# A change to a kernel

A Trainium2 kernel in Tile for eight cores. Each change is traced through the code before it is run; then its result is given, and at the end why.

## The inputs

From the reference program:

~~~python
kernel_name = 'mk_adj_resnorm_d2_adj_r2_9cea06'
~~~

The reference program's inputs, by name, type and shape, before any split over the cores:

~~~text
x: bfloat16 [4096, 128]
adj: bfloat16 [4096, 4096]
L0_gnn_W1: bfloat16 [128, 128]
L0_gnn_b1: bfloat16 [128]
L0_gnn_W2: bfloat16 [128, 128]
L0_gnn_b2: bfloat16 [128]
L1_gnn_W1: bfloat16 [128, 128]
L1_gnn_b1: bfloat16 [128]
L1_gnn_W2: bfloat16 [128, 128]
L1_gnn_b2: bfloat16 [128]
~~~

## The kernel

This version passes the check below.

~~~python
from concourse import mybir, bass
F32 = mybir.dt.float32
BF = mybir.dt.bfloat16
F16 = mybir.dt.float16
I32 = mybir.dt.int32
U32 = mybir.dt.uint32
ACTF = mybir.ActivationFunctionType
ALU = mybir.AluOpType
AX = mybir.AxisListType
BETA = 2.0 ** -10
def input_shard_spec():
    s = (("core_a", "core_b", "hbm"), None)
    return {"x": s, "adj": s}
def kernel(tc, ins, outs):
    nc = tc.nc
    out = outs[0]
    te, ve, se, ge = nc.tensor, nc.vector, nc.scalar, nc.gpsimd
    with tc.sbuf_pool(name="sb", bufs=1) as sb, tc.psum_pool(name="ps", bufs=1) as pp, tc.tile_pool(
        name="dr", bufs=1, space=bass.MemoryType.DRAM
    ) as dr:
        A = sb.tile([128, 3, 4096], BF, name="A")
        AT = sb.tile([128, 8, 4, 512], BF, name="AT")
        xs = sb.tile([128, 4, 128], BF, name="xs")
        wts = {k: sb.tile([128, 128], BF, name=k) for k in ("L0_gnn_W1", "L0_gnn_W2", "L1_gnn_W1", "L1_gnn_W2")}
        Y1 = sb.tile([128, 4, 8, 128], F16, name="Y1")
        Z = sb.tile([128, 4, 8, 128], F16, name="Z")
        R = sb.tile([128, 8, 4, 128], BF, name="R")
        Y2 = sb.tile([128, 4, 8, 129], BF, name="Y2")
        X1 = sb.tile([128, 4, 8, 128], BF, name="X1")
        H2 = sb.tile([128, 4, 8, 128], BF, name="H2")
        FIN = sb.tile([128, 8, 4, 128], BF, name="FIN")
        T = dr.tile([4096, 128], BF, name="T")
        K = [sb.tile([128, 4, 1024], F32, name="K%d" % i) for i in range(2)]
        with tc.collective(
            replica_groups=[list(range(8))],
            shared_outs=[Y1[:], Z[:], R[:], Y2[:], X1[:], H2[:], FIN[:], T[:]],
            sems=29,
        ) as cc, tc.manual_schedule():
            sems = list(cc.sems)
            def bcast(dst, src, pat, acq=None):
                s = sems.pop(0)
                inc = cc.remote_dma_broadcast_einops(dst, src, remote_sem=s, repeat=pat)
                cc.wait_inc(s, inc, acquire=[dst if acq is None else acq])
            def big(dt=F32, n=1024):
                return pp.tile([128, n], dt, name="big", tag="big", bufs=2)
            def misc(dt=F32, n=512):
                return pp.tile([128, n], dt, name="misc", tag="misc", bufs=2)
            def acc():
                return pp.tile([128, 512], F32, name="acc", tag="acc", bufs=2)
            xv = ins["x"][:, :].rearrange("(p t) f -> p t f", p=128)
            av = ins["adj"][:, :].rearrange("(p t) j -> p t j", p=128)
            se.preload_act_table_set("natural_log_exp_and_others")
            se.dma_start(out=xs[:], in_=xv)
            brow = {k: sb.tile([1, 128], BF, name=k + "r") for k in ("L0_gnn_b1", "L0_gnn_b2", "L1_gnn_b2")}
            b1c0 = sb.tile([128, 1], BF, name="b1c0")
            for k in ("L0_gnn_W1", "L0_gnn_W2"):
                se.dma_start(out=wts[k][:], in_=ins[k][:, :])
            for k in brow:
                se.dma_start(out=brow[k][:], in_=ins[k][:].unsqueeze(0))
            pieces = [(t, h * 2048, 2048) for t in range(3) for h in range(2)] + [(3, q * 1024, 1024) for q in range(4)]
            def At(t, c0):
                if t == 3:
                    return A[:, 0 if c0 < 2048 else 1, (c0 % 2048):(c0 % 2048) + 1024]
                return A[:, t, c0:c0 + 2048]
            for t, c0, n in pieces[:6]:
                nc.sync.dma_start(out=At(t, c0), in_=av[:, t, c0:c0 + n])
            def load_last():
                for t, c0, n in pieces[6:]:
                    nc.sync.dma_start(out=At(t, c0), in_=av[:, t, c0:c0 + n])
                nc.sync.dma_start(out=b1c0[:], in_=ins["L1_gnn_b1"][:].unsqueeze(1))
                for k in ("L1_gnn_W1", "L1_gnn_W2"):
                    nc.sync.dma_start(out=wts[k][:], in_=ins[k][:, :])
            zero = sb.tile([128, 512], BF, name="zero")
            ve.memset(zero[:], 0.0)
            onesb = sb.tile([128, 128], BF, name="onesb")
            ve.memset(onesb[:], 1.0)
            def warm(n):
                junkp = misc()
                for _ in range(n):
                    te.matmul(junkp[:], lhsT=zero[:, 0:128], rhs=zero[:], start=True, stop=True)
            warm(9)
            dif = sb.tile([128, 128], I32, name="dif")
            ge.iota(dif[:], pattern=[[1, 128]], base=0, channel_multiplier=-1)
            idb = sb.tile([128, 128], BF, name="idb")
            ve.tensor_scalar(idb[:], dif[:], 0.0, None, ALU.is_equal)
            idh = sb.tile([128, 128], F16, name="idh")
            ve.tensor_copy(out=idh[:], in_=idb[:])
            negb = sb.tile([128, 128], BF, name="negb")
            ve.memset(negb[:], -1.0)
            ve.memset(R[:], 0.0)
            eps5 = sb.tile([128, 1], F32, name="eps5")
            ve.memset(eps5[:], 1e-5)
            ion = sb.tile([128, 128], I32, name="ion")
            ge.iota(ion[:], pattern=[[1, 128]], base=0, channel_multiplier=0)
            ionb = sb.tile([128, 128], BF, name="ionb")
            ioh = sb.tile([128, 32], I32, name="ioh")
            ge.iota(ioh[:], pattern=[[1, 4], [512, 8]], base=0, channel_multiplier=0)
            iohf = sb.tile([128, 32], F32, name="iohf")
            for i in range(2):
                ge.iota(K[i][:].rearrange("p a b -> p (a b)").bitcast(U32), pattern=[[1, 4], [512, 8], [4, 128]], base=0,
                        channel_multiplier=0)
            xT = sb.tile([128, 512], BF, name="xT")
            xw1 = sb.tile([128, 4, 128], F32, name="xw1")
            xw2 = sb.tile([128, 4, 129], BF, name="xw2")
            xb = sb.tile([128, 4, 128], F32, name="xb")
            b1bc = sb.tile([128, 128], F32, name="b1bc")
            b1c = sb.tile([128, 1], F32, name="b1c")
            b2k = sb.tile([128, 128], BF, name="b2k")
            def xside1():
                m = misc(BF, 1024)
                for t in range(4):
                    te.transpose(m[:, t * 128:(t + 1) * 128], xs[:, t, :], idb[:])
                ve.tensor_copy(out=xT[:], in_=m[:, 0:512])
            def xside2():
                m = misc()
                for t in range(4):
                    te.matmul(m[:, t * 128:(t + 1) * 128], lhsT=xT[:, t * 128:(t + 1) * 128], rhs=wts["L0_gnn_W1"][:],
                              start=(t == 0), stop=(t == 3), skip_group_check=True)
                ve.tensor_copy(out=xw1[:].rearrange("p t f -> p (t f)"), in_=m[:])
            def xside2b():
                m = misc()
                for t in range(4):
                    te.matmul(m[:, t * 128:(t + 1) * 128], lhsT=xT[:, t * 128:(t + 1) * 128], rhs=wts["L0_gnn_W2"][:],
                              start=(t == 0), stop=(t == 3), skip_group_check=True)
                ve.tensor_copy(out=xw2[:, :, 0:128], in_=m[:].rearrange("p (t f) -> p t f", t=4))
                ve.memset(xw2[:, :, 128], 1.0)
            def xside3():
                m = misc()
                for i, k in enumerate(("L0_gnn_b1", "L0_gnn_b2", "L1_gnn_b2")):
                    te.matmul(m[:, i * 128:(i + 1) * 128], lhsT=onesb[0:1, :], rhs=brow[k][:], start=(i == 0),
                              stop=(i == 2), skip_group_check=True)
                ve.tensor_copy(out=b1bc[:], in_=m[:, 0:128])
                for t in range(4):
                    ve.tensor_tensor(xb[:, t, :], m[:, 128:256], xs[:, t, :], ALU.add)
                ve.tensor_scalar(b2k[:], m[:, 256:384], 1.0 / 128, None, ALU.mult)
                ve.tensor_copy(out=ionb[:], in_=ion[:])
                ve.tensor_copy(out=iohf[:], in_=ioh[:])
            deg = sb.tile([128, 4], F32, name="deg")
            degp = sb.tile([128, 3, 2], F32, name="degp")
            ld = sb.tile([128, 4], F32, name="ld")
            d = sb.tile([128, 4], F32, name="d")
            y1 = sb.tile([128, 4, 128], F16, name="y1")
            def piece(t, c0, n):
                ptt = big(BF, 2048)
                for q in range(n // 128):
                    a, tj = q // 4, q % 4
                    te.transpose(ptt[:, q * 128:(q + 1) * 128], At(t, c0)[:, a * 512 + tj:a * 512 + 512:4], idb[:])
                def evac(eng, a, m):
                    o = AT[:, c0 // 512 + a:c0 // 512 + a + m, :, t * 128:(t + 1) * 128]
                    i = ptt[:, a * 512:(a + m) * 512].rearrange("p (a b c) -> p a b c", a=m, b=4)
                    if eng is se:
                        se.activation(out=o, in_=i, func=ACTF.Copy)
                    else:
                        ve.tensor_copy(out=o, in_=i)
                if t == 3 and c0 == 3072:
                    evac(ve, 0, 1)
                    evac(se, 1, 1)
                else:
                    for a in range(0, n // 512, 2):
                        evac(ve, a, 2)
            def accum(t, c0, n):
                junk = sb.tile([128, 2048], BF, name="junk", tag="junk", bufs=1)
                se.activation(out=junk[:], in_=At(t, c0), func=ACTF.Copy,
                              accum_out=degp[:, t, c0 // 2048:c0 // 2048 + 1])
            def degree(t):
                if t < 3:
                    se.activation(out=ld[:, t:t + 1], in_=degp[:, t, 0:1], func=ACTF.Ln, bias=degp[:, t, 1:2])
                else:
                    pd = misc()
                    for r in range(8):
                        for tj in range(4):
                            te.matmul(pd[:, 0:1], lhsT=AT[:, r, tj, t * 128:(t + 1) * 128], rhs=onesb[:, 0:1],
                                      start=(r == 0 and tj == 0), stop=(r == 7 and tj == 3))
                    se.activation(out=ld[:, t:t + 1], in_=pd[:, 0:1], func=ACTF.Ln)
                se.activation(out=d[:, t:t + 1], in_=ld[:, t:t + 1], func=ACTF.Exp, scale=-0.5)
                se.activation(out=y1[:, t, :], in_=xw1[:, t, :], func=ACTF.Copy, scale=d[:, t:t + 1])
                bcast(Y1[:, t, :, :], y1[:, t, :], "R p f -> S p R f")
                if t < 3:
                    ge.tensor_tensor(deg[:, t:t + 1], degp[:, t, 0:1], degp[:, t, 1:2], ALU.add)
                else:
                    ve.tensor_copy(out=deg[:, t:t + 1], in_=pd[:, 0:1])
            a1 = [acc(), acc()]
            def reg(a, t):
                return a[t % 2][:, (t // 2) * 128:(t // 2 + 1) * 128]
            def lap(a, Y, t, tj, start=False, stop=False):
                for r in range(8):
                    te.matmul(a(t), lhsT=AT[:, r, tj, t * 128:(t + 1) * 128],
                              rhs=Y[:, tj, r, 0:128], start=start and r == 0, stop=stop and r == 7,
                              skip_group_check=True)
            def lap1(t, tj):
                lap(lambda t: reg(a1, t), Y1, t, tj, start=(tj == 0 and t < 2), stop=(tj == 3))
            accum(*pieces[0])
            accum(*pieces[1])
            piece(*pieces[0])
            xside1()
            xside2()
            piece(*pieces[1])
            degree(0)
            accum(*pieces[2])
            accum(*pieces[3])
            piece(*pieces[2])
            xside2b()
            piece(*pieces[3])
            load_last()
            degree(1)
            accum(*pieces[4])
            accum(*pieces[5])
            xside3()
            piece(*pieces[4])
            piece(*pieces[5])
            degree(2)
            lap1(0, 0)
            lap1(1, 0)
            for i in range(6, 10):
                piece(*pieces[i])
            lap1(2, 0)
            degree(3)
            bcast(T[:, :].rearrange("(r p t) f -> r p t f", r=8, t=4), xw2[:, :, 0:128], "R p t f -> S R p t f", T[:, :])
            ve.tensor_copy(out=b1c[:], in_=b1c0[:])
            lap1(3, 0)
            for tj in range(1, 3):
                for t in range(4):
                    lap1(t, tj)
            zv = sb.tile([128, 4, 128], F32, name="zv")
            zn = sb.tile([128, 4, 128], F16, name="zn")
            zT = sb.tile([128, 4, 128], F16, name="zT")
            z2 = sb.tile([128, 4, 128], F16, name="z2")
            sq = sb.tile([128, 4], F32, name="sq")
            hm = sb.tile([128, 4, 3], BF, name="hm")
            r1 = sb.tile([128, 4], F32, name="r1")
            rT = sb.tile([3, 4, 128], BF, name="rT")
            cs = sb.tile([128, 4], F32, name="cs")
            al = sb.tile([128, 4], F32, name="al")
            nb = sb.tile([128, 4], F32, name="nb")
            ncs = sb.tile([128, 4], F32, name="ncs")
            def z_v(t):
                c = slice(t, t + 1)
                ve.scalar_tensor_tensor(zv[:, t, :], reg(a1, t), d[:, c], b1bc[:], ALU.mult, ALU.add)
            def z_n(t):
                ve.scalar_tensor_tensor(zn[:, t, :], zv[:, t, :], 0.1, zv[:, t, :], ALU.mult, ALU.max)
                junk = sb.tile([128, 128], F32, name="zsq", tag="zsq", bufs=2)
                se.activation(out=junk[:], in_=zn[:, t, :], func=ACTF.Square, accum_out=sq[:, t:t + 1])
            def z_t(t):
                zp[t] = misc(F16, 1024)
                te.transpose(zp[t][:, 0:128], zn[:, t, :], idh[:])
            def z_s(t):
                ve.tensor_copy(out=zT[:, t, :], in_=zp[t][:, 0:128])
                se.activation(out=z2[:, t, :], in_=zp[t][:, 0:128], func=ACTF.Copy, scale=2.0)
                bcast(Z[:, t, :, :], zT[:, t, :], "R p c -> S p R c")
            def sq_split(a, b):
                c = slice(a, b)
                ve.tensor_copy(out=hm[:, c, 0], in_=sq[:, c])
                ve.tensor_tensor(r1[:, c], sq[:, c], hm[:, c, 0], ALU.subtract)
                ve.tensor_copy(out=hm[:, c, 1], in_=r1[:, c])
                ve.tensor_tensor(hm[:, c, 2], r1[:, c], hm[:, c, 1], ALU.subtract)
            def sq_send(a, b):
                pr = misc(BF, 1024)
                for t in range(a, b):
                    te.transpose(pr[0:3, t * 128:(t + 1) * 128], hm[:, t, :], idb[:])
                ve.tensor_copy(out=rT[:, a:b, :].rearrange("p a b -> p (a b)"), in_=pr[0:3, a * 128:b * 128])
                bcast(R[0:3, :, a:b, :], rT[:, a:b, :], "R p t c -> S p R t c")
            def key_scale(a, b):
                c = slice(a, b)
                ve.tensor_scalar(cs[:, c], sq[:, c], mu[:], 1e-18, ALU.add, ALU.add)
                ve.reciprocal(al[:, c], cs[:, c])
                ge.tensor_scalar(ncs[:, c], cs[:, c], -1.0, None, ALU.mult)
                ve.scalar_tensor_tensor(nb[:, c], al[:, c], -1.0, sq[:, c], ALU.mult, ALU.mult)
                ve.tensor_scalar(nb[:, c], nb[:, c], -BETA, None, ALU.add)
            zp = {}
            mu = sb.tile([128, 1], F32, name="mu")
            mj = sb.tile([128, 4], F32, name="mj")
            lap1(0, 3)
            z_v(0)
            lap1(1, 3)
            z_n(0)
            z_v(1)
            z_n(1)
            lap1(2, 3)
            z_t(0)
            z_s(0)
            z_v(2)
            z_n(2)
            lap1(3, 3)
            z_t(1)
            z_s(1)
            z_v(3)
            z_t(2)
            z_n(3)
            z_s(2)
            z_t(3)
            sq_split(0, 3)
            z_s(3)
            sq_send(0, 3)
            pm = misc()
            te.matmul(pm[:, 0:3], lhsT=onesb[:], rhs=hm[:, 0:3, 0], start=True, stop=True)
            se.activation(out=mj[:, 0:3], in_=pm[:, 0:3], func=ACTF.Copy, accum_out=mu[:], scale=1.0 / (384 * 16))
            key_scale(0, 3)
            sq_split(3, 4)
            key_scale(3, 4)
            xg = A[:, 0, 0:2048].rearrange("p (a b c) -> p a b c", a=4, b=4)
            oh = A[:, 0, 2048:4096].rearrange("p (a b c) -> p a b c", a=4, b=4)
            eh = sb.tile([128, 16, 32], BF, name="eh")
            d2 = sb.tile([128, 4], F32, name="d2")
            S = sb.tile([128, 4, 4], F32, name="S")
            y2 = sb.tile([128, 4, 129], BF, name="y2")
            vv, v8 = {}, {}
            lab = sb.tile([128, 16], U32, name="lab")
            lp = sb.tile([128, 16], U32, name="lp")
            lh = sb.tile([128, 16], U32, name="lh")
            lpf = sb.tile([128, 16], F32, name="lpf")
            lhf = sb.tile([128, 16], F32, name="lhf")
            s1 = sb.tile([128, 4, 4], F32, name="s1")
            ls = sb.tile([128, 4, 4], F32, name="ls")
            sr = sb.tile([128, 4, 4], F32, name="sr")
            ss = sb.tile([128, 4], F32, name="ss")
            l2 = sb.tile([128, 4], F32, name="l2")
            noh = A[:, 2, 0:2048].rearrange("p (a b) -> p a b", a=16)
            def gram(t, tj):
                k16 = K[t % 2][:].rearrange("p a b -> p (a b)").bitcast(F16)
                g = big()
                for e in range(2):
                    te.matmul(g[:, e * 512:(e + 1) * 512], lhsT=z2[:, t, :],
                              rhs=Z[:, tj, 4 * e:4 * e + 4, :].rearrange("p a b -> p (a b)"), start=True, stop=False)
                for e in range(2):
                    te.matmul(g[:, e * 512:(e + 1) * 512], lhsT=negb[:], rhs=R[:, 4 * e:4 * e + 4, tj, :], start=False,
                              stop=True)
                se.activation(out=k16[:, tj * 2048 + 1:(tj + 1) * 2048:2], in_=g[:], func=ACTF.Identity,
                              bias=nb[:, t:t + 1], scale=al[:, t:t + 1])
                if tj == 0:
                    vv[t] = sb.tile([128, 4, 8], F32, name="vv", tag="vv", bufs=2)
                ve.max(out=vv[t][:, tj, :], in_=K[t % 2][:, tj, :])
                if tj == 3:
                    v8[t] = sb.tile([128, 8], F32, name="v8", tag="v8", bufs=2)
                    ve.max(out=v8[t][:], in_=vv[t][:].rearrange("p a b -> p (a b)"))
            def post_v8(t):
                c = slice(t, t + 1)
                ve.tensor_scalar(s1[:, t, :], v8[t][:].bitcast(F16)[:, 1:8:2], BETA, ncs[:, c], ALU.add, ALU.mult)
                ve.tensor_scalar(lab[:, 4 * t:4 * t + 4], v8[t][:].bitcast(U32)[:, 0:4], 0xFFF, None, ALU.bitwise_and)
                ve.tensor_scalar(s1[:, t, :], s1[:, t, :], 0.0, 1e-10, ALU.max, ALU.add)
            def gather(t, ks=range(4)):
                for k in ks:
                    ge.indirect_dma_start(out=xg[:, t, k, :], out_offset=None, in_=T[:, :],
                                          in_offset=bass.IndirectOffsetOnAxis(ap=lab[:, 4 * t + k:4 * t + k + 1], axis=0))
            def pa(t, i):
                c = slice(t, t + 1)
                if i == 0:
                    se.activation(out=ls[:, t, :], in_=s1[:, t, :], func=ACTF.Ln)
                elif i == 1:
                    se.activation(out=sr[:, t, :], in_=ls[:, t, :], func=ACTF.Exp, scale=0.5)
                elif i == 2:
                    se.activation(out=S[:, t, :], in_=sr[:, t, :], func=ACTF.Exp, scale=-0.5, accum_out=ss[:, c])
                elif i == 3:
                    se.activation(out=l2[:, c], in_=ss[:, c], func=ACTF.Ln, bias=deg[:, c])
                elif i == 4:
                    se.activation(out=d2[:, c], in_=l2[:, c], func=ACTF.Exp, scale=-0.5)
            def send_y2(t, eng):
                if eng is se:
                    se.activation(out=y2[:, t, :], in_=xw2[:, t, :], func=ACTF.Copy, scale=d2[:, t:t + 1])
                else:
                    eng.tensor_scalar(y2[:, t, :], xw2[:, t, :], d2[:, t:t + 1], None, ALU.mult)
                bcast(Y2[:, t, :, :], y2[:, t, :], "R p f -> S p R f")
            a2 = [acc(), acc()]
            todo2 = [(tj, t, r) for tj in range(3) for t in range(4) for r in range(8)]
            def lap2(n):
                for tj, t, r in todo2[:n]:
                    te.matmul(reg(a2, t), lhsT=AT[:, r, tj, t * 128:(t + 1) * 128], rhs=Y2[:, tj, r, 0:128],
                              start=(tj == 0 and r == 0 and t < 2), stop=False, skip_group_check=True)
                del todo2[:n]
            for t in range(4):
                for c in range(4):
                    gram(t, c)
                    if t == 0 and c == 0:
                        sq_send(3, 4)
                    if t and c == 0:
                        post_v8(t - 1)
                    if t > 1 and c == 0:
                        pa(t - 2, 3)
                        pa(t - 2, 4)
                        send_y2(t - 2, ge)
                    if t and c:
                        pa(t - 1, c - 1)
                    if t and c == 1:
                        gather(t - 1, range(3 if t == 3 else 4))
                    if (t, c) >= (2, 3):
                        lap2(5)
            pa(2, 3)
            pa(2, 4)
            send_y2(2, se)
            gather(2, range(3, 4))
            post_v8(3)
            for i in range(5):
                pa(3, i)
            gather(3, range(1))
            send_y2(3, se)
            gather(3, range(1, 4))
            lap2(64 - 25)
            ve.tensor_scalar(lp[:], lab[:], 2, 127, ALU.logical_shift_right, ALU.bitwise_and)
            ve.tensor_scalar(lh[:], lab[:], 0xE03, None, ALU.bitwise_and)
            ve.tensor_copy(out=lpf[:], in_=lp[:])
            ve.tensor_copy(out=lhf[:], in_=lh[:])
            def one_hot(t, eng):
                for q in range(4 * t, 4 * t + 4):
                    ve.tensor_scalar(noh[:, q, :], ionb[:], lpf[:, q:q + 1], None, ALU.is_equal)
                m = misc(BF, 1024)
                for k in range(4):
                    te.transpose(m[:, k * 128:(k + 1) * 128], noh[:, 4 * t + k, :], idb[:])
                o = oh[:, t, :, :].rearrange("p k i -> p (k i)")
                if eng is se:
                    se.activation(out=o, in_=m[:, 0:512], func=ACTF.Copy)
                else:
                    ve.tensor_copy(out=o, in_=m[:, 0:512])
            one_hot(0, se)
            one_hot(1, se)
            lap2(16)
            one_hot(2, se)
            one_hot(3, se)
            lap2(16)
            ve.tensor_tensor(eh[:], iohf[:].unsqueeze(1).broadcast_to([128, 16, 32]),
                             lhf[:].unsqueeze(2).broadcast_to([128, 16, 32]), ALU.is_equal)
            ve.tensor_tensor(eh[:], eh[:], S[:].rearrange("p t k -> p (t k)").unsqueeze(2).broadcast_to([128, 16, 32]),
                             ALU.mult)
            wm = sb.tile([128, 16, 32], BF, name="wm")
            w = sb.tile([128, 16], F32, name="w")
            ml = misc()
            for q in range(16):
                te.matmul(ml[:, q * 32:(q + 1) * 32], lhsT=oh[:, q // 4, q % 4, :], rhs=Y2[:, :, :, 128],
                          start=(q == 0), stop=(q == 15), skip_group_check=True)
            dws = A[:, 1, 0:2048].rearrange("p (a b) -> p a b", a=16)
            def w_m(hh):
                hs = slice(hh * 8, hh * 8 + 8)
                ve.tensor_tensor(wm[:, hs, :], ml[:, hh * 256:(hh + 1) * 256].rearrange("p (a b) -> p a b", a=8),
                                 eh[:, hs, :], ALU.mult)
            def w_r(hh):
                hs = slice(hh * 8, hh * 8 + 8)
                ve.tensor_reduce(w[:, hs], wm[:, hs, :], AX.X, ALU.add)
            def w_d(t):
                for q in range(4 * t, 4 * t + 4):
                    if q in (2, 3, 6, 7, 11, 15):
                        se.activation(out=dws[:, q, :], in_=idb[:], func=ACTF.Copy, scale=w[:, q:q + 1])
                    else:
                        (ge if q in (10, 14) else ve).tensor_scalar(dws[:, q, :], idb[:], w[:, q:q + 1], None, ALU.mult)
            w_m(0)
            w_m(1)
            w_r(0)
            w_r(1)
            for t in range(4):
                w_d(t)
            todo2 += [(3, t, r) for t in range(4) for r in range(8)]
            lap2(32)
            for t in range(4):
                for k in range(4):
                    te.matmul(reg(a2, t), lhsT=dws[:, 4 * t + k, :], rhs=xg[:, t, k, :], start=False,
                              stop=(t > 1 and k == 3), skip_group_check=True)
            rt = sb.tile([128, 4, 128], F32, name="rt")
            x1 = sb.tile([128, 4, 128], BF, name="x1")
            x1f = sb.tile([128, 4, 128], F32, name="x1f")
            st = sb.tile([128, 4, 6], F32, name="st")
            mv = sb.tile([128, 4, 2], F32, name="mv")
            lv = sb.tile([128, 4], F32, name="lv")
            rstd = sb.tile([128, 4], F32, name="rstd")
            def ln_r(t):
                ve.scalar_tensor_tensor(rt[:, t, :], reg(a2, t), d2[:, t:t + 1], xb[:, t, :],
                                        ALU.mult, ALU.add)
            def ln_s(t):
                ve.bn_stats(st[:, t, :], rt[:, t, :])
            def ln_g(t):
                ve.bn_aggr(mv[:, t, :], st[:, t, :])
                se.activation(out=lv[:, t:t + 1], in_=mv[:, t, 1:2], func=ACTF.Ln, bias=eps5[:])
                se.activation(out=rstd[:, t:t + 1], in_=lv[:, t:t + 1], func=ACTF.Exp, scale=-0.5)
            nmr = sb.tile([128, 4], F32, name="nmr")
            def ln_b(t):
                if t < 3:
                    ve.scalar_tensor_tensor(nmr[:, t:t + 1], mv[:, t, 0:1], -1.0, rstd[:, t:t + 1], ALU.mult, ALU.mult)
                    se.activation(out=x1[:, t, :], in_=rt[:, t, :], func=ACTF.Identity, bias=nmr[:, t:t + 1],
                                  scale=rstd[:, t:t + 1])
                else:
                    ve.tensor_scalar(x1[:, t, :], rt[:, t, :], mv[:, t, 0:1], rstd[:, t:t + 1], ALU.subtract, ALU.mult)
                bcast(X1[:, t, :, :], x1[:, t, :], "R p f -> S p R f")
            ln_r(0)
            ln_s(0)
            ln_r(1)
            ln_g(0)
            ln_s(1)
            ln_r(2)
            ln_g(1)
            ln_b(0)
            ln_s(2)
            ln_r(3)
            ln_g(2)
            ln_b(1)
            ln_s(3)
            ln_g(3)
            ln_b(2)
            ln_b(3)
            for t in range(4):
                ve.tensor_scalar(x1f[:, t, :], rt[:, t, :], mv[:, t, 0:1], rstd[:, t:t + 1], ALU.subtract, ALU.mult)
            warm(9)
            def two():
                b = big()
                return [b[:, 0:512], b[:, 512:1024]]
            a3 = two() + two()
            a3b = sb.tile([128, 512], BF, name="a3b")
            hT = sb.tile([128, 512], BF, name="hT")
            h2 = sb.tile([128, 4, 128], BF, name="h2")
            ph1 = misc()
            ph2 = misc()
            def lapT(a, Y, t, tj):
                for r in range(8):
                    te.matmul(a[t][:, 0:128], lhsT=Y[:, tj, r, :],
                              rhs=AT[:, r, tj, t * 128:(t + 1) * 128], start=(tj == 0 and r == 0), stop=(tj == 3 and r == 7),
                              skip_group_check=True)
            def h_a(t):
                c = slice(t * 128, (t + 1) * 128)
                ve.tensor_copy(out=a3b[:, c], in_=a3[t][:, 0:128])
            def h_b(t):
                c = slice(t * 128, (t + 1) * 128)
                te.matmul(ph1[:, c], lhsT=wts["L1_gnn_W1"][:], rhs=a3b[:, c], start=(t == 0), stop=(t == 3),
                          skip_group_check=True)
                se.activation(out=hT[:, c], in_=ph1[:, c], func=ACTF.Relu, bias=b1c[:])
            def h_c(t):
                c = slice(t * 128, (t + 1) * 128)
                te.matmul(ph2[:, c], lhsT=hT[:, c], rhs=wts["L1_gnn_W2"][:], start=(t == 0), stop=(t == 3),
                          skip_group_check=True)
                ve.tensor_copy(out=h2[:, t, :], in_=ph2[:, c])
                bcast(H2[:, t, :, :], h2[:, t, :], "R p f -> S p R f")
            for tj in range(3):
                for t in range(2):
                    lapT(a3, X1, t, tj)
            lapT(a3, X1, 0, 3)
            h_a(0)
            lapT(a3, X1, 1, 3)
            h_a(1)
            h_b(0)
            for tj in range(4):
                lapT(a3, X1, 2, tj)
                if tj == 0:
                    h_c(0)
                    h_b(1)
                if tj == 1:
                    h_c(1)
            h_a(2)
            for tj in range(4):
                lapT(a3, X1, 3, tj)
                if tj == 0:
                    h_b(2)
                if tj == 1:
                    h_c(2)
            h_a(3)
            a4 = [acc(), acc()] + two()
            def lap4(t, tj):
                if tj == 0:
                    te.matmul(a4[t][:, 0:128], lhsT=onesb[:], rhs=b2k[:], start=True, stop=False,
                              skip_group_check=True)
                lap(lambda t: a4[t][:, 0:128], H2, t, tj, stop=(tj == 3))
            ro = sb.tile([128, 4, 128], F32, name="ro")
            fo = sb.tile([128, 4, 128], BF, name="fo")
            st2 = sb.tile([128, 4, 6], F32, name="st2")
            mv2 = sb.tile([128, 4, 2], F32, name="mv2")
            lv2 = sb.tile([128, 4], F32, name="lv2")
            rs2 = sb.tile([128, 4], F32, name="rs2")
            ov = out[:, :].rearrange("(r p t) f -> p r t f", r=8, t=4)
            def fin_r(t):
                ve.scalar_tensor_tensor(ro[:, t, :], a4[t][:, 0:128], 0.0, x1f[:, t, :], ALU.max, ALU.add)
            def fin_s(t):
                ve.bn_stats(st2[:, t, :], ro[:, t, :])
            def fin_g(t):
                ve.bn_aggr(mv2[:, t, :], st2[:, t, :])
                se.activation(out=lv2[:, t:t + 1], in_=mv2[:, t, 1:2], func=ACTF.Ln, bias=eps5[:])
                se.activation(out=rs2[:, t:t + 1], in_=lv2[:, t:t + 1], func=ACTF.Exp, scale=-0.5)
            def fin_f(t):
                ve.tensor_scalar(fo[:, t, :], ro[:, t, :], mv2[:, t, 0:1], rs2[:, t:t + 1], ALU.subtract, ALU.mult)
            def fin_send(t, n):
                bcast(FIN[:, :, t:t + n, :], fo[:, t:t + n, :], "R p t f -> S p R t f")
            def fin_out(t):
                nc.sync.dma_start(out=ov[:, :, t:t + 2, :], in_=FIN[:, :, t:t + 2, :])
            lap4(0, 0)
            h_b(3)
            lap4(1, 0)
            h_c(3)
            for tj in range(1, 3):
                for t in range(2):
                    lap4(t, tj)
            lap4(0, 3)
            fin_r(0)
            fin_s(0)
            fin_g(0)
            lap4(1, 3)
            fin_r(1)
            fin_s(1)
            fin_g(1)
            fin_f(0)
            fin_f(1)
            fin_send(0, 2)
            fin_out(0)
            for t in range(2, 4):
                for tj in range(4):
                    lap4(t, tj)
                fin_r(t)
                fin_s(t)
                fin_g(t)
                fin_f(t)
                fin_send(t, 1)
            fin_out(2)
~~~

## The check

Each version is built for the chip and then run in the instruction-level simulator with its race detector on. The run must end, and the outputs must be finite and agree with the reference within bounds. A version can fail by a data race, a semaphore race, a deadlock, NaN or inf, wrong values, a read of memory that it has not written, or a refusal by the build. The simulator fills memory that was never written with NaN and refuses most reads of bytes that still belong to an earlier tile. Tile gives a tile its slot at its first write; tiles of one tag take their slots in the order in which the code first writes them, while other ready work may be reordered; a deadlock over slots is found when the kernel is built.

## Change 1, to the kernel above

~~~diff
--- before.py
+++ after.py
@@ -123,24 +123,27 @@
                     te.matmul(m[:, t * 128:(t + 1) * 128], lhsT=xT[:, t * 128:(t + 1) * 128], rhs=wts["L0_gnn_W2"][:],
                               start=(t == 0), stop=(t == 3), skip_group_check=True)
                 ve.tensor_copy(out=xw2[:, :, 0:128], in_=m[:].rearrange("p (t f) -> p t f", t=4))
-                ve.memset(xw2[:, :, 128], 1.0)
+                ge.memset(xw2[:, :, 128], 1.0)
             def xside3():
                 m = misc()
                 for i, k in enumerate(("L0_gnn_b1", "L0_gnn_b2", "L1_gnn_b2")):
                     te.matmul(m[:, i * 128:(i + 1) * 128], lhsT=onesb[0:1, :], rhs=brow[k][:], start=(i == 0),
                               stop=(i == 2), skip_group_check=True)
+                return m
+            def xside4(m):
                 ve.tensor_copy(out=b1bc[:], in_=m[:, 0:128])
                 for t in range(4):
                     ve.tensor_tensor(xb[:, t, :], m[:, 128:256], xs[:, t, :], ALU.add)
                 ve.tensor_scalar(b2k[:], m[:, 256:384], 1.0 / 128, None, ALU.mult)
                 ve.tensor_copy(out=ionb[:], in_=ion[:])
                 ve.tensor_copy(out=iohf[:], in_=ioh[:])
+                ve.tensor_copy(out=b1c[:], in_=b1c0[:])
             deg = sb.tile([128, 4], F32, name="deg")
             degp = sb.tile([128, 3, 2], F32, name="degp")
             ld = sb.tile([128, 4], F32, name="ld")
             d = sb.tile([128, 4], F32, name="d")
             y1 = sb.tile([128, 4, 128], F16, name="y1")
-            def piece(t, c0, n):
+            def piece(t, c0, n, mid=None):
                 ptt = big(BF, 2048)
                 for q in range(n // 128):
                     a, tj = q // 4, q % 4
@@ -158,6 +161,8 @@
                 else:
                     for a in range(0, n // 512, 2):
                         evac(ve, a, 2)
+                        if a == 0 and mid is not None:
+                            mid()
             def accum(t, c0, n):
                 junk = sb.tile([128, 2048], BF, name="junk", tag="junk", bufs=1)
                 se.activation(out=junk[:], in_=At(t, c0), func=ACTF.Copy,
@@ -193,31 +198,31 @@
             accum(*pieces[1])
             piece(*pieces[0])
             xside1()
-            xside2()
-            piece(*pieces[1])
+            piece(*pieces[1], mid=xside2)
             degree(0)
             accum(*pieces[2])
             accum(*pieces[3])
             piece(*pieces[2])
-            xside2b()
             piece(*pieces[3])
             load_last()
             degree(1)
             accum(*pieces[4])
             accum(*pieces[5])
-            xside3()
             piece(*pieces[4])
+            mb = xside3()
             piece(*pieces[5])
             degree(2)
             lap1(0, 0)
             lap1(1, 0)
-            for i in range(6, 10):
+            for i in range(6, 9):
                 piece(*pieces[i])
             lap1(2, 0)
+            piece(*pieces[9])
+            lap1(3, 0)
             degree(3)
+            xside2b()
             bcast(T[:, :].rearrange("(r p t) f -> r p t f", r=8, t=4), xw2[:, :, 0:128], "R p t f -> S R p t f", T[:, :])
-            ve.tensor_copy(out=b1c[:], in_=b1c0[:])
-            lap1(3, 0)
+            xside4(mb)
             for tj in range(1, 3):
                 for t in range(4):
                     lap1(t, tj)
@@ -243,60 +248,91 @@
             def z_t(t):
                 zp[t] = misc(F16, 1024)
                 te.transpose(zp[t][:, 0:128], zn[:, t, :], idh[:])
-            def z_s(t):
-                ve.tensor_copy(out=zT[:, t, :], in_=zp[t][:, 0:128])
-                se.activation(out=z2[:, t, :], in_=zp[t][:, 0:128], func=ACTF.Copy, scale=2.0)
-                bcast(Z[:, t, :, :], zT[:, t, :], "R p c -> S p R c")
-            def sq_split(a, b):
+            def sq_split(a, b, i):
                 c = slice(a, b)
-                ve.tensor_copy(out=hm[:, c, 0], in_=sq[:, c])
-                ve.tensor_tensor(r1[:, c], sq[:, c], hm[:, c, 0], ALU.subtract)
-                ve.tensor_copy(out=hm[:, c, 1], in_=r1[:, c])
-                ve.tensor_tensor(hm[:, c, 2], r1[:, c], hm[:, c, 1], ALU.subtract)
-            def sq_send(a, b):
+                if i == 0:
+                    ve.tensor_copy(out=hm[:, c, 0], in_=sq[:, c])
+                elif i == 1:
+                    ve.tensor_tensor(r1[:, c], sq[:, c], hm[:, c, 0], ALU.subtract)
+                elif i == 2:
+                    ve.tensor_copy(out=hm[:, c, 1], in_=r1[:, c])
+                else:
+                    ve.tensor_tensor(hm[:, c, 2], r1[:, c], hm[:, c, 1], ALU.subtract)
+            def sq_t(a, b):
                 pr = misc(BF, 1024)
                 for t in range(a, b):
                     te.transpose(pr[0:3, t * 128:(t + 1) * 128], hm[:, t, :], idb[:])
+                return pr
+            def sq_send(a, b, pr):
                 ve.tensor_copy(out=rT[:, a:b, :].rearrange("p a b -> p (a b)"), in_=pr[0:3, a * 128:b * 128])
                 bcast(R[0:3, :, a:b, :], rT[:, a:b, :], "R p t c -> S p R t c")
-            def key_scale(a, b):
+            def key_scale(a, b, i):
                 c = slice(a, b)
-                ve.tensor_scalar(cs[:, c], sq[:, c], mu[:], 1e-18, ALU.add, ALU.add)
-                ve.reciprocal(al[:, c], cs[:, c])
-                ge.tensor_scalar(ncs[:, c], cs[:, c], -1.0, None, ALU.mult)
-                ve.scalar_tensor_tensor(nb[:, c], al[:, c], -1.0, sq[:, c], ALU.mult, ALU.mult)
-                ve.tensor_scalar(nb[:, c], nb[:, c], -BETA, None, ALU.add)
+                if i == 0:
+                    ve.tensor_scalar(cs[:, c], sq[:, c], mu[:], 1e-18, ALU.add, ALU.add)
+                    ge.tensor_scalar(ncs[:, c], cs[:, c], -1.0, None, ALU.mult)
+                elif i == 1:
+                    ve.reciprocal(al[:, c], cs[:, c])
+                elif i == 2:
+                    ve.scalar_tensor_tensor(nb[:, c], al[:, c], -1.0, sq[:, c], ALU.mult, ALU.mult)
+                else:
+                    ve.tensor_scalar(nb[:, c], nb[:, c], -BETA, None, ALU.add)
             zp = {}
             mu = sb.tile([128, 1], F32, name="mu")
             mj = sb.tile([128, 4], F32, name="mj")
+            def z_e(t):
+                ve.tensor_copy(out=zT[:, t, :], in_=zp[t][:, 0:128])
+                se.activation(out=z2[:, t, :], in_=zp[t][:, 0:128], func=ACTF.Copy, scale=2.0)
+            def z_b(t):
+                bcast(Z[:, t, :, :], zT[:, t, :], "R p c -> S p R c")
+            def warm_big(n):
+                j = big()
+                for _ in range(n):
+                    te.matmul(j[:, 0:512], lhsT=zero[:, 0:128], rhs=zero[:], start=True, stop=True)
             lap1(0, 3)
             z_v(0)
             lap1(1, 3)
             z_n(0)
             z_v(1)
+            lap1(2, 3)
             z_n(1)
-            lap1(2, 3)
             z_t(0)
-            z_s(0)
+            z_e(0)
+            z_b(0)
             z_v(2)
-            z_n(2)
             lap1(3, 3)
             z_t(1)
-            z_s(1)
+            z_e(1)
+            z_n(2)
+            sq_split(0, 2, 0)
             z_v(3)
+            sq_split(0, 2, 1)
             z_t(2)
             z_n(3)
-            z_s(2)
+            sq_split(0, 2, 2)
+            z_e(2)
+            sq_split(0, 2, 3)
+            warm_big(1)
             z_t(3)
-            sq_split(0, 3)
-            z_s(3)
-            sq_send(0, 3)
+            pr = sq_t(0, 2)
             pm = misc()
-            te.matmul(pm[:, 0:3], lhsT=onesb[:], rhs=hm[:, 0:3, 0], start=True, stop=True)
-            se.activation(out=mj[:, 0:3], in_=pm[:, 0:3], func=ACTF.Copy, accum_out=mu[:], scale=1.0 / (384 * 16))
-            key_scale(0, 3)
-            sq_split(3, 4)
-            key_scale(3, 4)
+            te.matmul(pm[:, 0:2], lhsT=onesb[:], rhs=hm[:, 0:2, 0], start=True, stop=True)
+            warm_big(3)
+            sq_split(2, 4, 0)
+            z_e(3)
+            sq_send(0, 2, pr)
+            z_b(1)
+            z_b(2)
+            se.activation(out=mj[:, 0:2], in_=pm[:, 0:2], func=ACTF.Copy, accum_out=mu[:], scale=1.0 / (256 * 16))
+            sq_split(2, 4, 1)
+            key_scale(0, 2, 0)
+            sq_split(2, 4, 2)
+            key_scale(0, 2, 1)
+            sq_split(2, 4, 3)
+            key_scale(0, 2, 2)
+            key_scale(0, 2, 3)
+            for i in range(4):
+                key_scale(2, 4, i)
             xg = A[:, 0, 0:2048].rearrange("p (a b c) -> p a b c", a=4, b=4)
             oh = A[:, 0, 2048:4096].rearrange("p (a b c) -> p a b c", a=4, b=4)
             eh = sb.tile([128, 16, 32], BF, name="eh")
@@ -370,19 +406,22 @@
                 for c in range(4):
                     gram(t, c)
                     if t == 0 and c == 0:
-                        sq_send(3, 4)
+                        pr = sq_t(2, 4)
+                        sq_send(2, 4, pr)
+                        z_b(3)
                     if t and c == 0:
                         post_v8(t - 1)
-                    if t > 1 and c == 0:
-                        pa(t - 2, 3)
-                        pa(t - 2, 4)
+                    if t and c >= 2:
+                        pa(t - 1, c - 2)
+                    if t > 1 and c < 3:
+                        pa(t - 2, c + 2)
+                    if t > 1 and c == 2:
                         send_y2(t - 2, ge)
-                    if t and c:
-                        pa(t - 1, c - 1)
                     if t and c == 1:
                         gather(t - 1, range(3 if t == 3 else 4))
-                    if (t, c) >= (2, 3):
+                    if (t, c) >= (3, 0):
                         lap2(5)
+            pa(2, 2)
             pa(2, 3)
             pa(2, 4)
             send_y2(2, se)
@@ -393,7 +432,7 @@
             gather(3, range(1))
             send_y2(3, se)
             gather(3, range(1, 4))
-            lap2(64 - 25)
+            lap2(64 - 20)
             ve.tensor_scalar(lp[:], lab[:], 2, 127, ALU.logical_shift_right, ALU.bitwise_and)
             ve.tensor_scalar(lh[:], lab[:], 0xE03, None, ALU.bitwise_and)
             ve.tensor_copy(out=lpf[:], in_=lp[:])
@@ -426,31 +465,6 @@
                 te.matmul(ml[:, q * 32:(q + 1) * 32], lhsT=oh[:, q // 4, q % 4, :], rhs=Y2[:, :, :, 128],
                           start=(q == 0), stop=(q == 15), skip_group_check=True)
             dws = A[:, 1, 0:2048].rearrange("p (a b) -> p a b", a=16)
-            def w_m(hh):
-                hs = slice(hh * 8, hh * 8 + 8)
-                ve.tensor_tensor(wm[:, hs, :], ml[:, hh * 256:(hh + 1) * 256].rearrange("p (a b) -> p a b", a=8),
-                                 eh[:, hs, :], ALU.mult)
-            def w_r(hh):
-                hs = slice(hh * 8, hh * 8 + 8)
-                ve.tensor_reduce(w[:, hs], wm[:, hs, :], AX.X, ALU.add)
-            def w_d(t):
-                for q in range(4 * t, 4 * t + 4):
-                    if q in (2, 3, 6, 7, 11, 15):
-                        se.activation(out=dws[:, q, :], in_=idb[:], func=ACTF.Copy, scale=w[:, q:q + 1])
-                    else:
-                        (ge if q in (10, 14) else ve).tensor_scalar(dws[:, q, :], idb[:], w[:, q:q + 1], None, ALU.mult)
-            w_m(0)
-            w_m(1)
-            w_r(0)
-            w_r(1)
-            for t in range(4):
-                w_d(t)
-            todo2 += [(3, t, r) for t in range(4) for r in range(8)]
-            lap2(32)
-            for t in range(4):
-                for k in range(4):
-                    te.matmul(reg(a2, t), lhsT=dws[:, 4 * t + k, :], rhs=xg[:, t, k, :], start=False,
-                              stop=(t > 1 and k == 3), skip_group_check=True)
             rt = sb.tile([128, 4, 128], F32, name="rt")
             x1 = sb.tile([128, 4, 128], BF, name="x1")
             x1f = sb.tile([128, 4, 128], F32, name="x1f")
@@ -458,47 +472,80 @@
             mv = sb.tile([128, 4, 2], F32, name="mv")
             lv = sb.tile([128, 4], F32, name="lv")
             rstd = sb.tile([128, 4], F32, name="rstd")
+            nmr = sb.tile([128, 4], F32, name="nmr")
+            def w_m(t):
+                hs = slice(t * 4, t * 4 + 4)
+                ve.tensor_tensor(wm[:, hs, :], ml[:, t * 128:(t + 1) * 128].rearrange("p (a b) -> p a b", a=4),
+                                 eh[:, hs, :], ALU.mult)
+            def w_r(t):
+                hs = slice(t * 4, t * 4 + 4)
+                ve.tensor_reduce(w[:, hs], wm[:, hs, :], AX.X, ALU.add)
+            def w_d(t):
+                for k, eng in enumerate((ve, se, se, ve) if t == 0 else (ve, se, ge, ve)):
+                    q = 4 * t + k
+                    if eng is se:
+                        se.activation(out=dws[:, q, :], in_=idb[:], func=ACTF.Copy, scale=w[:, q:q + 1])
+                    else:
+                        eng.tensor_scalar(dws[:, q, :], idb[:], w[:, q:q + 1], None, ALU.mult)
+            def mm2(t):
+                for r in range(8):
+                    te.matmul(reg(a2, t), lhsT=AT[:, r, 3, t * 128:(t + 1) * 128], rhs=Y2[:, 3, r, 0:128],
+                              start=False, stop=False, skip_group_check=True)
+                for k in range(4):
+                    te.matmul(reg(a2, t), lhsT=dws[:, 4 * t + k, :], rhs=xg[:, t, k, :], start=False,
+                              stop=(t > 1 and k == 3), skip_group_check=True)
             def ln_r(t):
-                ve.scalar_tensor_tensor(rt[:, t, :], reg(a2, t), d2[:, t:t + 1], xb[:, t, :],
-                                        ALU.mult, ALU.add)
+                ve.scalar_tensor_tensor(rt[:, t, :], reg(a2, t), d2[:, t:t + 1], xb[:, t, :], ALU.mult, ALU.add)
             def ln_s(t):
                 ve.bn_stats(st[:, t, :], rt[:, t, :])
             def ln_g(t):
                 ve.bn_aggr(mv[:, t, :], st[:, t, :])
                 se.activation(out=lv[:, t:t + 1], in_=mv[:, t, 1:2], func=ACTF.Ln, bias=eps5[:])
                 se.activation(out=rstd[:, t:t + 1], in_=lv[:, t:t + 1], func=ACTF.Exp, scale=-0.5)
-            nmr = sb.tile([128, 4], F32, name="nmr")
             def ln_b(t):
-                if t < 3:
-                    ve.scalar_tensor_tensor(nmr[:, t:t + 1], mv[:, t, 0:1], -1.0, rstd[:, t:t + 1], ALU.mult, ALU.mult)
-                    se.activation(out=x1[:, t, :], in_=rt[:, t, :], func=ACTF.Identity, bias=nmr[:, t:t + 1],
-                                  scale=rstd[:, t:t + 1])
-                else:
-                    ve.tensor_scalar(x1[:, t, :], rt[:, t, :], mv[:, t, 0:1], rstd[:, t:t + 1], ALU.subtract, ALU.mult)
+                ve.scalar_tensor_tensor(nmr[:, t:t + 1], mv[:, t, 0:1], -1.0, rstd[:, t:t + 1], ALU.mult, ALU.mult)
+                se.activation(out=x1[:, t, :], in_=rt[:, t, :], func=ACTF.Identity, bias=nmr[:, t:t + 1],
+                              scale=rstd[:, t:t + 1])
                 bcast(X1[:, t, :, :], x1[:, t, :], "R p f -> S p R f")
+            w_m(0)
+            w_m(1)
+            w_r(0)
+            w_d(0)
+            w_r(1)
+            w_d(1)
+            mm2(0)
+            w_m(2)
             ln_r(0)
+            mm2(1)
+            w_r(2)
             ln_s(0)
+            w_m(3)
+            ln_g(0)
+            w_d(2)
             ln_r(1)
-            ln_g(0)
+            mm2(2)
+            ln_b(0)
             ln_s(1)
+            w_r(3)
+            ln_g(1)
+            w_d(3)
             ln_r(2)
-            ln_g(1)
-            ln_b(0)
+            mm2(3)
+            ln_b(1)
             ln_s(2)
             ln_r(3)
             ln_g(2)
-            ln_b(1)
             ln_s(3)
+            ln_b(2)
             ln_g(3)
-            ln_b(2)
             ln_b(3)
             for t in range(4):
                 ve.tensor_scalar(x1f[:, t, :], rt[:, t, :], mv[:, t, 0:1], rstd[:, t:t + 1], ALU.subtract, ALU.mult)
-            warm(9)
+            warm(4)
             def two():
                 b = big()
                 return [b[:, 0:512], b[:, 512:1024]]
-            a3 = two() + two()
+            a3 = [acc()] + two() + [acc()]
             a3b = sb.tile([128, 512], BF, name="a3b")
             hT = sb.tile([128, 512], BF, name="hT")
             h2 = sb.tile([128, 4, 128], BF, name="h2")
@@ -524,29 +571,26 @@
                 ve.tensor_copy(out=h2[:, t, :], in_=ph2[:, c])
                 bcast(H2[:, t, :, :], h2[:, t, :], "R p f -> S p R f")
             for tj in range(3):
-                for t in range(2):
+                for t in range(3):
                     lapT(a3, X1, t, tj)
             lapT(a3, X1, 0, 3)
             h_a(0)
             lapT(a3, X1, 1, 3)
             h_a(1)
             h_b(0)
-            for tj in range(4):
-                lapT(a3, X1, 2, tj)
-                if tj == 0:
-                    h_c(0)
-                    h_b(1)
-                if tj == 1:
-                    h_c(1)
+            lapT(a3, X1, 2, 3)
             h_a(2)
-            for tj in range(4):
-                lapT(a3, X1, 3, tj)
-                if tj == 0:
-                    h_b(2)
-                if tj == 1:
-                    h_c(2)
+            h_c(0)
+            h_b(1)
+            lapT(a3, X1, 3, 0)
+            h_c(1)
+            h_b(2)
+            lapT(a3, X1, 3, 1)
+            h_c(2)
+            lapT(a3, X1, 3, 2)
+            lapT(a3, X1, 3, 3)
             h_a(3)
-            a4 = [acc(), acc()] + two()
+            a4 = [acc()] + two() + [acc()]
             def lap4(t, tj):
                 if tj == 0:
                     te.matmul(a4[t][:, 0:128], lhsT=onesb[:], rhs=b2k[:], start=True, stop=False,
~~~

### Trace

1. Hunks, in order.
 - `ge.memset(xw2[:, :, 128], 1.0)` replaces the `ve` form.
 - `xside3` returns its misc tile. `xside4(m)` evacuates it and now also copies `b1c`.
 - `piece` gains `mid`, called after the first evacuation.
 - The prologue moves `xside2` into piece 1, `xside3` between pieces 4 and 5, `xside2b` after `degree(3)`, and `lap1(3, 0)` before `degree(3)`.
 - The z phase is cut into `z_e`, `z_b`, `sq_split`, `sq_t`, `sq_send`, `key_scale`. Row squares go in pairs (0,2),(2,4). `warm_big` uses tag big. `mu` averages two tiles.
 - The gram loop has new `pa` slots, `lap2(5)` from (3,0), then `lap2(64 - 20)`.
 - `w_m`, `w_r`, `w_d` and the last matmuls are per t (`mm2`), interleaved with the layer norm.
 - `warm(4)`. `a3` and `a4` become acc, two halves of one big tile, acc. Layer-2 laps are reordered.

2. The memset: bf16, SBUF, [128,4] with a step of 129 elements, on GpSimd. SBUF is reachable by that engine. Column 128 is disjoint from `xw2[:, :, 0:128]`, written by `xside2b`. `send_y2` reads both, and Tile tracks both writes. Legal.

3. Does the long life of `mb` block the misc tag (two slots)? First writes in order: warm, xside1, xside2, xside3 (`mb`), `pd` of `degree(3)`, xside2b, with `mb` read only in `xside4(mb)` afterwards. At xside2b's first matmul `mb` holds one slot. The other is `pd`'s, whose readers are the `Ln` into `ld` and `ve.tensor_copy(out=deg[:, t:t + 1], in_=pd[:, 0:1])`, both earlier in the code. A slot is therefore free without `xside4`. A strict rotation would hand xside2b the slot of `mb`, but a slot comes from the free pool at the first write, so `pd`'s serves.

4. Names moved later: `xw2` is first read by the T broadcast, right after `xside2b`. `xw1` is written in piece 1's `mid`, before `degree(0)`. Piece 1 has t=0, n=2048, so it takes the `else` branch and `mid` runs at a=0. `b1bc`, written in `xside4`, is first read by `z_v(0)`; `xb` by `ln_r`, `ionb` and `iohf` by the one-hot stage, `b2k` by `lap4`, `b1c` by `h_b`. All later. `b1c0` is loaded in `load_last`, earlier.

5. `lap1(3, 0)` before `degree(3)`: it reads `AT[:, r, 0, 384:512]` for r up to 7, complete after piece 9, which now precedes it. Its bank a1[1] was started by `lap1(1, 0)` with start at r=0. It needs Y1[:,0] only, already awaited by `lap1(0, 0)`. No core waits for its own later send.

6. The z phase and misc: `z_t(2)` takes a slot, read by `z_e(2)`. Then `z_t(3)`, `pr = sq_t(0, 2)` and `pm` want slots, and `z_e(3)` comes after the `pm` matmul. Is that a cycle? zp[3] holds slot one; pr takes the slot freed by `z_e(2)`; pm must wait for `z_e(3)`, since `sq_send` comes later still.
 The `z_e(3)` copy on `ve` is preceded there by `sq_split(0, 2, 3)` and `sq_split(2, 4, 0)`. The latter needs `sq[:, 2:4]` from `se` Squares of zn. On `se`, the z2 activation for t=3 needs only the transpose of `z_t(3)`. None needs a TensorE instruction from pm onward. TensorE stalls at pm, the other engines proceed, and pm gets its slot. This three-tile demand crosses the code order, so it depends on other ready work passing the blocked matmul, which the rule permits.

7. `warm_big(1)` and `warm_big(3)` take big slots after piece 9 and before `gram(0,0)`. They have no reader, just as `warm` has none, and free on their own completion. Both matmuls write one bank with start=True.

8. Squares: `sq_split(0,2,0..3)` reads sq 0 and 1, from `z_n(0)` and `z_n(1)`. Steps i=0,1,2,3 are issued in that order for both pairs, so r1 and hm columns exist before use. `pm[:, 0:2]` reads `hm[:, 0:2, 0]`. `mu` is then a sum over 256 rows divided by 256*16, the same one-sixteenth of a mean as before. It feeds al and ncs consistently, so only the key scale moves slightly. `key_scale(2,4,i)` follows with mu ready.

9. Broadcast order: Z0, R(0:2), Z1, Z2, then after `gram(0,0)` R(2:4) and Z3. `gram(0,0)` needs Z0 and R tj=0; `gram(0,1)` Z1, R tj=1; `gram(0,2)` the second R; `gram(0,3)` Z3. Every send precedes the first wait on its data. The early `ve.memset(R[:], 0.0)` still precedes this core's Y1 contribution through the `ve` evacuations, which peers need before they can send R.

10. Semaphores: Y1 4, T 1, Z 4, R 2, Y2 4, X1 4, H2 4, FIN 3, total 26 against `sems=29`. Each has its own, popped in the same code order on every core.

11. `pa` by hand. t=1: c=2 pa(0,0), c=3 pa(0,1). t=2: pa(0,2), pa(0,3), then pa(1,0), pa(0,4), `send_y2(0)`, then pa(1,1). t=3: pa(1,2), pa(1,3), pa(2,0), pa(1,4), `send_y2(1)`, pa(2,1). After the loop: pa(2,2..4), `send_y2(2)`. Each of these chains runs 0 to 4 once, after `post_v8` at c=0.
 `lap2(5)` runs at (3,0)..(3,3): 20 items, all tj=0, and Y2[0] was sent at (2,2). Then 44+16+16 makes 96, the length of todo2.

12. `mm2`: reg(a2,0) and reg(a2,2) share a bank at disjoint columns; start came only at tj=0, r=0, t<2. `ln_r(0)` now reads the bank with no stop issued and `mm2(2)` still to come. The Trainium skill states that last_mm has no observable effect and that a synchronised read of a partial sum is allowed. Columns of t=0 are final by then. Tile serializes same-bank accesses of two engines, so there is no collision, and `mm2(2)` adds without clearing bits.

13. `w_m(t)`: ml columns t*128..+128 viewed as [4,32], matching `wm[:, hs, :]`. `w_r` writes F32. `w_d` covers q=4t..4t+3 once; `ge` takes k=2 for t>0, SBUF operands only. wm and w are allocated in lines left in place. `ln_b(3)` writes nmr column 3 before use.

14. Acc and big: a3[0] takes acc after a2[0]'s last read, `ln_r(2)`; a3[3] after `ln_r(3)`. a3[1] and a3[2] are separate banks of one big tile, so starts for t=1 and t=2 do not clear each other. a4[0] waits for `h_a(0)`, a4[3] for `h_a(3)`, both earlier; a4's big tile takes the other slot. First writes keep code order: a3[0], a3[3], a4[0], a4[3]. `h_b` and `h_c` run 0,1,2,3 with start at t=0, and each `h_a(t)` precedes `h_b(t)`.

15. Weighing: no missing producer, no unordered access, no count error was found. The riskiest accesses are the misc slot for pm, closed by `z_e(3)` depending only on work before pm, and `ln_r(0)` on an unstopped bank, where same-bank serialization closes the collision with `mm2(2)`. A slot deadlock at pm or at xside2b is the remaining doubt. The forecast is that it passes.

Verdict before the run: it passes the check (chance of passing: 82 in 100).

### Result

The version passed the check.

## Why change 1 passed

A near version was refused by the build:

~~~text
ValueError: I-276 (InstTensorCopy): ins[0], tensor 'misc_271', is in PSUM, which the Pool engine (nc.gpsimd) cannot read or write, and the compiler refuses it. Issue this instruction on nc.vector or nc.scalar, or give it a tensor in SBUF
~~~

From that version to this one:

~~~diff
--- before.py
+++ after.py
@@ -123,5 +123,5 @@
                     te.matmul(m[:, t * 128:(t + 1) * 128], lhsT=xT[:, t * 128:(t + 1) * 128], rhs=wts["L0_gnn_W2"][:],
                               start=(t == 0), stop=(t == 3), skip_group_check=True)
-                ge.tensor_copy(out=xw2[:, :, 0:128], in_=m[:].rearrange("p (t f) -> p t f", t=4))
+                ve.tensor_copy(out=xw2[:, :, 0:128], in_=m[:].rearrange("p (t f) -> p t f", t=4))
                 ge.memset(xw2[:, :, 128], 1.0)
             def xside3():
@@ -204,5 +204,4 @@
             accum(*pieces[3])
             piece(*pieces[2])
-            xside2b()
             piece(*pieces[3])
             load_last()
@@ -222,4 +221,5 @@
             lap1(3, 0)
             degree(3)
+            xside2b()
             bcast(T[:, :].rearrange("(r p t) f -> r p t f", r=8, t=4), xw2[:, :, 0:128], "R p t f -> S R p t f", T[:, :])
             xside4(mb)
~~~

The place that could most easily have broken is the split of engines inside `xside2b`. Change 1 moves `memset(xw2[:, :, 128], 1.0)` to `ge` but leaves `ve.tensor_copy(out=xw2[:, :, 0:128], in_=m[:].rearrange("p (t f) -> p t f", t=4))` on the vector engine. There `m = misc()` comes from `pp`, the PSUM pool, while `xw2` is in SBUF. The copy reads PSUM, the memset touches only SBUF, so each engine can reach its operands.

The near version had the copy on `ge`. Its message names I-276 (InstTensorCopy), `ins[0]`, tensor `misc_271` in PSUM, refused for the Pool engine; the copy in `xside2b` is the differing instruction that fits. The kernel before the change also kept it on `ve`.

The rule comes from the message, and the Trainium skill's PSUM page agrees: GpSimd cannot touch PSUM. The near version also called `xside2b()` between pieces 2 and 3, where the earlier passing kernel called it, so that position does not explain the refusal. No near version with only the engine or only the position changed was run. The other new `ge` work, `dws` for q=6 from `idb` and `w` (q=10 and 14 were on `ge` already), has SBUF operands only.

The trace in hindsight. The forecast was right. A loose count in step 7: it says both matmuls, while `warm_big(1)` issues one and `warm_big(3)` three, four in all, which changes nothing in its conclusion. Recounted: 26 broadcasts against 29 semaphores, and 20 + 44 + 16 + 16 = 96 items of `todo2`. Step 2 checked the new memset's memory but did not mention the PSUM copy beside it, which the near version got wrong; step 13 made the same check for `ge` on `dws`. Steps 3 and 6 carried the slot argument, and the build's success settles their open doubt over `pm` and `xside2b` for this version. Step 6 rested on the stated freedom to reorder ready work. The simulator pass settles nothing about the chip.

To carry over. When work moves to GpSimd, check instruction by instruction which memory each operand is in: a memset of SBUF may move, but a copy out of a PSUM tile beside it must stay on VectorE or ScalarE.
